# A change to a kernel

A Trainium2 kernel in raw Bass. Each change is traced through the code before it is run; then its result is given, and at the end why.

## The inputs

The reference program's inputs, by name, type and shape:

~~~text
L0_attn_X: float32 [2, 2048, 512]
L0_attn_ln_g: float32 [512]
L0_attn_ln_b: float32 [512]
L0_attn_Wq: float32 [512, 512]
L0_attn_bq: float32 [512]
L0_attn_Wk: float32 [512, 512]
L0_attn_bk: float32 [512]
L0_attn_Wv: float32 [512, 512]
L0_attn_bv: float32 [512]
L0_attn_Wo: float32 [512, 512]
L0_attn_bo: float32 [512]
L0_ffn_gate_up_packed: int32 [2816, 64]
L0_ffn_gate_up_scales: float16 [4, 2816]
L0_ffn_down_packed: int32 [512, 176]
L0_ffn_down_scales: float16 [11, 512]
~~~

## The kernel

This version passes the check below. Parts that the changes do not touch are left out, as marked.

~~~python
import concourse.bass as bass
import concourse.mybir as mybir
F32 = mybir.dt.float32
F16 = mybir.dt.float16
BF16 = mybir.dt.bfloat16
I32 = mybir.dt.int32
U16 = mybir.dt.uint16
ALU = mybir.AluOpType
ACT = mybir.ActivationFunctionType
AX = mybir.AxisListType
B, S, D, H, DH = 2, 2048, 512, 16, 32
T = B * S
I = 1408
IC = I // 128
KC = D // 128
NT = T // 512
SC = float(1.0 / (32.0 ** 0.5))
NEG = -1.0e30
XS = 256.0
HS = 256.0
PS = 64.0
BASE = 16512
# ... lines 23 to 32 left out
LAG = 9
NE = 4
class Signal:
    def __init__(self, nc, name, step=1):
        self.sem, self.step, self.n, self.turn = nc.alloc_semaphore(name), step, 0, {}
    def up(self, key=None):
        self.n += self.step
        if key is not None:
            self.turn[key] = self.n
        return self.sem, self.step
    def at(self, key):
        return self.sem, self.turn.get(key, 0)
    def now(self):
        return self.sem, self.n
    def mark(self, key):
        self.turn[key] = self.n
class Ring:
    def __init__(self, banks):
        self.banks, self.took, self.place = banks, [], {}
    def take(self, key):
        if key not in self.place:
            self.place[key] = len(self.took)
            self.took.append(key)
        n = self.place[key]
        return self.banks[n % len(self.banks)], self.took[n - len(self.banks)] if n >= len(self.banks) else None
    def of(self, key):
        return self.banks[self.place[key] % len(self.banks)]
class Eng:
    def __init__(self, e):
        self.e, self.seen = e, {}
    def wait_ge(self, sem, value):
        if self.e is not None:
            assert value > 0, sem.name
            if self.seen.get(sem.name, 0) < value:
                self.seen[sem.name] = value
                self.e.wait_ge(sem, value)
    def then_inc(self, sem, value):
        return self
    def matmul(self, *a, **k):
        return self.e.matmul(*a, **k) if self.e else self
    def transpose(self, *a, **k):
        return self.e.transpose(*a, **k) if self.e else self
    def activation(self, *a, **k):
        return self.e.activation(*a, **k) if self.e else self
    def tensor_tensor(self, *a, **k):
        return self.e.tensor_tensor(*a, **k) if self.e else self
    def tensor_scalar(self, *a, **k):
        return self.e.tensor_scalar(*a, **k) if self.e else self
    def scalar_tensor_tensor(self, *a, **k):
        return self.e.scalar_tensor_tensor(*a, **k) if self.e else self
    def tensor_copy(self, *a, **k):
        return self.e.tensor_copy(*a, **k) if self.e else self
    def reduce_max(self, *a, **k):
        return self.e.reduce_max(*a, **k) if self.e else self
    def reciprocal(self, *a, **k):
        return self.e.reciprocal(*a, **k) if self.e else self
    def bn_stats(self, *a, **k):
        return self.e.bn_stats(*a, **k) if self.e else self
    def bn_aggr(self, *a, **k):
        return self.e.bn_aggr(*a, **k) if self.e else self
    def memset(self, *a, **k):
        return self.e.memset(*a, **k) if self.e else self
    def affine_select(self, *a, **k):
        return self.e.affine_select(*a, **k) if self.e else self
    def block_transpose(self, *a):
        return self.e.transpose(*a) if self.e else self
    def dma_start(self, *a, **k):
        return self.e.dma_start(*a, **k) if self.e else self
class Prog:
    def __init__(self, nc, a):
        self.nc, self.a, self.nuid = nc, a, 0
        self.xa = nc.dram_tensor("xa", [T, D], F32).ap()
        self.xc = nc.dram_tensor("xc", [T, D], F32).ap()
        self.dg = nc.dram_tensor("dg", [IC, 128, 1024], F16).ap()
        self.dd = nc.dram_tensor("dd", [IC, 128, 2 * D], F16).ap()
        self.dk = nc.dram_tensor("dk", [32, 4 * S], F16).ap()
        bank = [nc.alloc_psum_tensor(f"ps{i}", [128, 512], F32) for i in range(2)]
        pair = [nc.alloc_psum_tensor(f"pp{i}", [128, 2, 512], F32) for i in range(3)]
# ... lines 111 to 116 left out
        self.V = self.sign("dve_step")
# ... lines 118 to 121 left out
    def at(self, shape, dt, off):
        self.nuid += 1
        return self.nc.alloc_sbuf_tensor_at(f"sb{self.nuid}", list(shape), dt, offset=BASE + off)
    def sign(self, name, step=1):
        s = Signal(self.nc, name, step)
        self.signals.append(s)
        return s
    def constants(self):
        o = 0
        def take(shape, dt, size):
            nonlocal o
            t = self.at(shape, dt, o)
            o += (size + 31) // 32 * 32
            return t
# ... lines 136 to 142 left out
        self.mv = take([128, 4, 2], F32, 32)
        self.rr = take([128, 8], F32, 32)
        self.rs, self.r4 = self.rr[:, 0:4], self.rr[:, 4:8]
        self.w8 = take([128, 3, 8], F32, 96)
        self.w4 = take([128, 3, 4], F32, 48)
# ... lines 148 to 157 left out
        self.wg = self.at([128, IC, KC, 2, 128], F16, WG0)
        self.wd = self.at([128, IC, 2, D], F16, WD0)
# ... lines 160 to 179 left out
    def attention_memory(self):
        self.qs = self.at([128, 4, 2, S], F16, QS0)
        self.ks = self.at([128, 4, 2, S], F16, C0)
        self.v = self.at([128, 16, D], F32, C0 + 32768)
        o = QS0 + 32768
        self.kp = [self.at([128, 4, S], F16, KP0), self.at([128, 4, S], F16, o)]
        self.qp = [self.at([128, 4, S], F16, o + 65536 - 49152 * i) for i in range(2)]
        self.avn = self.qs[:, :, :, :].rearrange("p g a s -> p g (a s)").bitcast(F32)
def rsqrt_dve(e, p, out, x, scale, eps, mult, w, done=None, key=None):
    V = p.V
    v, g, t = w[:, 0, :], w[:, 1, :], w[:, 2, :]
    e.wait_ge(*V.now())
    e.tensor_scalar(v, x, scale / mult ** 2, eps / mult ** 2, ALU.mult, ALU.add).then_inc(*V.up())
    yield
    e.wait_ge(*V.now())
    e.tensor_scalar(t.bitcast(I32), v.bitcast(I32), 1, None, ALU.logical_shift_right).then_inc(*V.up())
    yield
    e.wait_ge(*V.now())
    e.tensor_scalar(g.bitcast(I32), t.bitcast(I32), -1.0, float(0x5F3759DF), ALU.mult, ALU.add).then_inc(*V.up())
    yield
    for n in range(3):
        e.wait_ge(*V.now())
        e.tensor_tensor(t, g, g, ALU.mult).then_inc(*V.up())
        yield
        e.wait_ge(*V.now())
        e.scalar_tensor_tensor(t, t, -0.5, v, ALU.mult, ALU.mult).then_inc(*V.up())
        yield
        e.wait_ge(*V.now())
        e.scalar_tensor_tensor(out if n == 2 else g, t, 1.5, g, ALU.add, ALU.mult).then_inc(
            *(done.up(key) if done and n == 2 else V.up()))
        yield
def norm_dve(e, p, ready, done, key, scale=1.0, eps=1e-5):
    V = p.V
    st, mv, rs, w = p.st, p.mv, p.rs, p.w4
    for tb in range(4):
        e.wait_ge(*ready)
        e.bn_stats(st[:, tb, :], p.xb[tb][:, :]).then_inc(*V.up())
        yield
        e.wait_ge(*V.now())
        e.bn_aggr(mv[:, tb, :], st[:, tb, :]).then_inc(*V.up())
        yield
    yield from rsqrt_dve(e, p, rs[:, :], mv[:, :, 1], scale, eps, 1.0, w)
    e.wait_ge(*V.now())
    for tb in range(4):
        x = p.xb[tb][:, :]
        e.tensor_scalar(x, x, mv[:, tb, 0:1], rs[:, tb:tb + 1], ALU.subtract, ALU.mult).then_inc(*done.up((*key, tb)))
        yield
class Ffn:
    def __init__(self, p, ph):
# ... lines 229 to 233 left out
        self.dst = dst.rearrange("(n t p) d -> n t p d", t=4, p=128)
        n = f"f{ph}_"
        self.x_in, self.res_in, self.stored = (p.sign(n + x, 16) for x in ("x_in", "res_in", "stored"))
        self.normed, self.turned = p.sign(n + "normed"), p.sign(n + "turned")
        self.x1_made, self.x2_made = p.sign(n + "x1_made"), p.sign(n + "x2_made")
        self.gu_done, self.ev_act, self.ev_dve = (p.sign(n + x) for x in ("gu_done", "ev_act", "ev_dve"))
        self.added, self.silu_done, self.h_made = (p.sign(n + x) for x in ("added", "silu_done", "h_made"))
        self.h1_made, self.h2_made, self.down_done = (p.sign(n + x) for x in ("h1_made", "h2_made", "down_done"))
        self.y_copied, self.squared, self.x_out = (p.sign(n + x) for x in ("y_copied", "squared", "x_out"))
        self.isd_made, self.rms_made, self.y_scaled = (p.sign(n + x) for x in ("isd_made", "rms_made", "y_scaled"))
        self.last_h, self.last_h2 = p.sign(n + "last_h"), p.sign(n + "last_h2")
        self.final_out = p.sign(n + "final_out")
        self.ring, self.Y = Ring(p.b[0:4]), p.b[4:8]
        if self.deq:
            self.pk_in, self.sc_in, self.vec_in, self.mk_out, self.w_out = (
                p.sign(n + x, 16) for x in ("pk_in", "sc_in", "vec_in", "mk_out", "w_out"))
            self.sc_wide, self.sc_turned, self.sc_kept = (p.sign(n + x) for x in ("sc_wide", "sc_turned", "sc_kept"))
            self.widened = p.sign(n + "widened")
            self.decoded, self.scaled, self.w_turned, self.w_kept, self.wl_kept = (
                p.sign(n + x) for x in ("decoded", "scaled", "w_turned", "w_kept", "wl_kept"))
            self.vec_turned, self.vec_kept = p.sign(n + "vec_turned"), p.sign(n + "vec_kept")
        else:
            self.wg_in, self.wd_in = ([p.sign(f"{n}{x}_in{i}", 16) for i in range(IC)] for x in ("wg", "wd"))
        self.plan = list(self.order())
    def order(self):
        deq, ph = self.deq, self.ph
        if deq:
            yield "scales",
            yield from self.norm_v(0)
            yield from self.norm_a(0)
            yield "decode", 0, 99
            yield "scaled", 0
# ... lines 266 to 274 left out
        for tt in range(NT):
# ... lines 276 to 321 left out
    def norm_v(self, tt):
        return [("stat", tt, tb) for tb in range(4)] + [("isd", tt)] * 13
    def norm_a(self, tt):
        return [("apply", tt, tb) for tb in range(4)]
    def gated(self, n):
        return (self.last_h if n == NT * IC - 1 else self.h_made).at(n)
    def split(self, n):
        return (self.last_h2 if n == NT * IC - 1 else self.h2_made).at(n)
    def wide(self, m):
        return (self.scaled if m % 3 == 2 else self.widened).at(m)
    def final(self, tt):
        return self.ph == 1 and tt == NT - 1
    def finish_a(self, tt):
        return [("square", tt, tb) for tb in range(4)]
    def finish_v(self, tt):
        return [("rms", tt)] * 12
    def finish_y(self, tt):
        return [("last", tt, tb) for tb in range(4)]
    def slots(self, tt):
        out = {}
        def place(events, quarters, counts):
            events = list(events)
            for at, k in zip(quarters, counts):
                out.setdefault(at, []).extend(events[:k])
                events = events[k:]
            assert not events
        def v(*chunks):
            return [(i, c) for i in chunks for c in (0, 1)]
        def a(*chunks):
            return [(i, c) for i in chunks for c in (2, 3)]
        if tt + 1 < NT:
            first = self.deq and tt == 0
            steps = self.norm_v(tt + 1)
            place(steps[:4], v(6, 7) if first else v(1, 2), (1, 1, 1, 1))
            if tt:
                place([("roots", tt)] * 14, ((4, 0), (4, 1), (5, 0), (5, 1)), (4, 3, 4, 3))
            else:
                place(steps[4:], v(8, 9) if first else v(3, 4), (4, 2, 4, 3))
            place(self.norm_a(tt + 1), a(9, 9) if first else a(5, 6), (2, 2) if first else (1, 1, 1, 1))
        elif self.ph == 0:
            place([("ahead_norm",)] * 24, v(3, 4, 7, 8, 9, 10), (2,) * 12)
        if tt:
            place(self.finish_a(tt - 1), a(2, 3), (1, 1, 1, 1))
            if tt + 1 == NT:
                place(self.finish_v(tt - 1), v(5, 6), (4, 2, 4, 2))
            place(self.finish_y(tt - 1), a(7, 8), (1, 1, 1, 1))
        return out
    def evacuated(self, tt, i, c, u):
        by = self.ev_act if c == 0 or (c == 1 and u == 1) else self.ev_dve
        return by.at((tt, i, c, u))
    def bank_free(self, key):
        what, *at = key
        if what == "group":
            return self.evacuated(*at)
        if what == "turn":
            return self.x2_made.at(tuple(at))
        i, part = divmod(at[0], 3)
        return self.w_kept.at(at[0]) if part < 2 else self.wl_kept.at(i)
    def acc_ready(self, n, c, u):
        tt, i = divmod(n, IC)
        if c == 2 and u == 1:
            return self.added.at(n)
        return self.evacuated(tt, i, c - 1, u) if not (c == 1 and u == 1) else self.ev_act.at((tt, i, 0, 1))
def ffn_pe(e, p, f):
    ring = f.ring
    for what, *at in f.plan:
# ... lines 388 to 422 left out
        elif what == "group":
            tt, i, c, u = at
            bank, before = ring.take(("group", tt, i, c, u))
            if before:
                e.wait_ge(*f.bank_free(before))
            e.wait_ge(*f.x2_made.at((tt, c)))
            if f.deq:
                e.wait_ge(*f.w_kept.at(3 * i + u))
            else:
                e.wait_ge(*f.wg_in[i].at(0))
            w = p.wg[:, IC - 1 - i, c, u, :]
            e.matmul(bank, w, p.x1[tt % 2][:, c, :], start=True, stop=False)
            e.matmul(bank, w, p.x2[tt % 2][:, c, :], start=False, stop=True).then_inc(*f.gu_done.up((tt, i, c, u)))
        elif what == "down":
            n, tb = at
            tt, i = divmod(n, IC)
            h1, h2, y = p.h1[n % 3], p.h2[n % 3], f.Y[tb]
            c = slice(128 * tb, 128 * tb + 128)
            e.wait_ge(*f.split(n))
            if i == 0 and tt:
                e.wait_ge(*f.y_copied.at((tt - 1, tb)))
            if i == 0 and tt == 0:
                e.wait_ge(*(f.vec_kept.at(0) if f.deq else p.out.y_made.at((1, 15))))
            if f.deq:
                e.wait_ge(*f.wl_kept.at(i))
            else:
                e.wait_ge(*f.wd_in[i].at(0))
            e.matmul(y, h1[:, c], p.wd[:, i, 0, :], start=i == 0, stop=False)
            e.matmul(y, h1[:, c], p.wd[:, i, 1, :], start=False, stop=False)
            e.matmul(y, h2[:, c], p.wd[:, i, 0, :], start=False, stop=i == IC - 1).then_inc(*f.down_done.up((n, tb)))
def widen_act(e, p, f, m):
    i, part = divmod(m, 3)
    if part == 2:
        return
    o = 384 * (i % 2) + 128 * part
    e.wait_ge(p.V.sem, f.decoded.turn.get(i, 0))
    if m >= 2:
        e.wait_ge(*f.w_turned.at(m - 2))
    e.activation(p.w32[m % 2][:, :, :].rearrange("p g (q b) -> p g q b", b=4),
                 p.vv[:, :, o:o + 128].bitcast(F16).rearrange("p b (g q) -> p g q b", g=4), ACT.Copy,
                 scale=16384.0).then_inc(*f.widened.up(m))
def ffn_act(e, p, f, plan):
    for what, *at in plan:
# ... lines 466 to 487 left out
        elif what == "weight":
# ... lines 489 to 491 left out
            if part < 2:
                e.activation(p.wg[:, IC - 1 - i, :, part, :], bank.rearrange("p (g o) -> p g o", g=4), ACT.Copy).then_inc(
                    *f.w_kept.up(at[0]))
            else:
                e.activation(p.wd[:, i, 0, :], bank, ACT.Copy).then_inc(*f.w_kept.up(at[0]))
            if at[0] + 2 < 3 * IC:
                widen_act(e, p, f, at[0] + 2)
# ... lines 499 to 538 left out
        elif what == "down":
            n, tb = at
            tt, i = divmod(n, IC)
            if i == IC - 1:
                e.wait_ge(*f.down_done.at((n, tb)))
                if f.final(tt):
                    e.wait_ge(*f.squared.now())
                    e.activation(p.junk[:, :], f.Y[tb], ACT.Square, accum_out=p.ss[:, tb:tb + 1]).then_inc(
                        *f.squared.up((tt, tb)))
                    continue
                if tt:
                    e.wait_ge(*f.x_out.at((tt - 1, tb)))
                e.activation(p.ysb[tb][:, :], f.Y[tb], ACT.Copy).then_inc(*f.y_copied.up((tt, tb)))
        elif what == "apply":
            tt, tb = at
            x = p.xb[tb][:, :]
            e.wait_ge(*f.isd_made.at(tt))
            e.activation(x, x, ACT.Identity, scale=p.rs[:, tb:tb + 1], bias=p.w4[:, 0, tb:tb + 1]).then_inc(
                *f.normed.up((tt, tb)))
        elif what == "last" and at[0] < NT - 1:
            tt, tb = at
            y = p.ysb[tb][:, :]
            e.wait_ge(*f.rms_made.at(tt))
            e.activation(y, y, ACT.Copy, scale=p.r4[:, tb:tb + 1]).then_inc(*f.y_scaled.up((tt, tb)))
        elif what == "square" and not f.final(at[0]):
            tt, tb = at
            e.wait_ge(*f.y_copied.at((tt, tb)))
            if f.squared.n:
                e.wait_ge(*f.squared.now())
            e.activation(p.junk[:, :], p.ysb[tb][:, :], ACT.Square, accum_out=p.ss[:, tb:tb + 1]).then_inc(
                *f.squared.up((tt, tb)))
def decode_dve(e, p, f, i):
# ... lines 571 to 576 left out
    for m in range(5):
        if m < 4:
            e.wait_ge(*p.V.now())
            e.tensor_scalar(p.t1[m % 2][:, :], u, 12 - 4 * m, 0x8000, ALU.logical_shift_left,
                            ALU.bitwise_and).then_inc(*p.V.up())
# ... lines 582 to 594 left out
def ffn_dve(e, p, f, plan, gens):
    V = p.V
    for what, *at in plan:
        if what == "stat":
            tt, tb = at
            e.wait_ge(*f.x_in.at(tt))
            e.bn_stats(p.st[:, tb, :], p.xb[tb][:, :]).then_inc(*V.up())
            e.wait_ge(*V.now())
            e.bn_aggr(p.mv[:, tb, :], p.st[:, tb, :]).then_inc(*V.up())
        elif what == "isd":
            tt = at[0]
            if ("n", tt) not in gens:
                gens["n", tt] = isd_dve(e, p, f, tt)
            next(gens["n", tt])
        elif what == "roots":
            tt = at[0]
            if ("q", tt) not in gens:
                gens["q", tt] = roots_dve(e, p, f, tt)
            next(gens["q", tt])
        elif what == "decode":
            i, k = at
            if ("d", i) not in gens:
                gens["d", i] = decode_dve(e, p, f, i)
            for _ in range(k):
                next(gens["d", i], 0)
        elif what == "turn":
            tt, c = at
            e.wait_ge(*f.x1_made.at((tt, c)))
            if tt >= 2 and c == 0:
                e.wait_ge(*f.gu_done.at((tt - 2, IC - 1, KC - 1, 1)))
            e.scalar_tensor_tensor(p.x2[tt % 2][:, c, :], f.ring.of(("turn", tt, c)), XS, p.x1[tt % 2][:, c, :],
                                   ALU.mult, ALU.subtract).then_inc(*f.x2_made.up((tt, c)))
        elif what == "weight":
            i, part = divmod(at[0], 3)
# ... lines 629 to 632 left out
        elif what == "vectors":
            e.wait_ge(*f.vec_turned.at(0))
            e.tensor_copy(p.bias[:, :, :].rearrange("p a b -> p (a b)"), p.b[7][:, 0:16]).then_inc(*f.vec_kept.up(0))
            e.wait_ge(*f.vec_kept.now())
            e.tensor_scalar(p.bias[:, 2, :], p.bias[:, 2, :], SC, None, ALU.mult).then_inc(*f.vec_kept.up(1))
            e.tensor_scalar(p.bias[:, 0:2, :], p.bias[:, 0:2, :], PS, None, ALU.mult).then_inc(*f.vec_kept.up(2))
        elif what == "evac":
            tt, i, c, u = at
# ... lines 641 to 648 left out
            e.scalar_tensor_tensor(a, f.ring.of(("group", *at)), p.sg[:, IC * u + i, c:c + 1], a, ALU.mult,
                                   ALU.add).then_inc(*f.ev_dve.up((tt, i, c, u)))
        elif what == "settle":
            if f.ph == 1:
                for q in range(4):
                    e.wait_ge(*p.out.stored[q].at((1, 3)))
        elif what == "silu":
# ... lines 656 to 658 left out
            elif n == NT * IC - 1:
                e.wait_ge(*f.silu_done.at(n))
                e.wait_ge(*f.ev_dve.at((NT - 1, IC - 1, 3, 1)))
                e.wait_ge(*f.h2_made.at(n - 2))
                e.tensor_tensor(p.h[n % 2][:, :], p.sil[n % 2][:, :], p.acc[1][n % 3][:, :], ALU.mult).then_inc(
                    *f.last_h.up(n))
        elif what == "h2" and at[0] == NT * IC - 1:
            n = at[0]
            e.wait_ge(*f.h1_made.at(n))
            e.wait_ge(*f.down_done.at((n - 3, 3)))
            e.tensor_tensor(p.h2[n % 3][:, :], p.h[n % 2][:, :], p.h1[n % 3][:, :], ALU.subtract).then_inc(
                *f.last_h2.up(n))
        elif what == "last" and at[0] == NT - 1:
            tt, tb = at
            x = p.xr[tb][:, :]
            e.wait_ge(*f.rms_made.at(tt))
            e.wait_ge(*f.res_in.at(tt))
            e.wait_ge(*f.squared.at((tt, tb)))
            e.scalar_tensor_tensor(x, f.Y[tb] if f.ph else p.ysb[tb][:, :], p.r4[:, tb:tb + 1], x, ALU.mult, ALU.add).then_inc(
                *f.final_out.up((tt, tb)))
        elif what == "rms":
            tt = at[0]
            if ("r", tt) not in gens:
                e.wait_ge(*f.squared.at((tt, 3)))
                gens["r", tt] = rsqrt_dve(e, p, p.r4[:, :], p.ss[:, :], 1.0 / D, 1e-6, 0.5, p.w5, f.rms_made, tt)
# ... lines 684 to 689 left out
def isd_dve(e, p, f, tt):
    yield from rsqrt_dve(e, p, p.rs[:, :], p.mv[:, :, 1], 1.0, 1e-5, 1.0, p.w4)
    e.wait_ge(*p.V.now())
    e.scalar_tensor_tensor(p.w4[:, 0, :], p.mv[:, :, 0], -1.0, p.rs[:, :], ALU.mult, ALU.mult).then_inc(*f.isd_made.up(tt))
    yield
def roots_dve(e, p, f, tt):
    V = p.V
    v, g, t = p.w8[:, 0, :], p.w8[:, 1, :], p.w8[:, 2, :]
    e.wait_ge(*V.now())
    e.tensor_scalar(v[:, 0:4], p.mv[:, :, 1], 1.0, 1e-5, ALU.mult, ALU.add).then_inc(*V.up())
    yield
    e.wait_ge(*f.squared.at((tt - 1, 3)))
    e.tensor_scalar(v[:, 4:8], p.ss[:, :], 4.0 / D, 4e-6, ALU.mult, ALU.add).then_inc(*V.up())
    yield
    e.wait_ge(*V.now())
    e.tensor_scalar(t.bitcast(I32), v.bitcast(I32), 1, None, ALU.logical_shift_right).then_inc(*V.up())
    yield
    e.wait_ge(*V.now())
    e.tensor_scalar(g.bitcast(I32), t.bitcast(I32), -1.0, float(0x5F3759DF), ALU.mult, ALU.add).then_inc(*V.up())
    yield
    for n in range(3):
        e.wait_ge(*V.now())
        e.tensor_tensor(t, g, g, ALU.mult).then_inc(*V.up())
        yield
        e.wait_ge(*V.now())
        e.scalar_tensor_tensor(t, t, -0.5, v, ALU.mult, ALU.mult).then_inc(*V.up())
        yield
        e.wait_ge(*V.now())
        e.scalar_tensor_tensor(p.rr[:, :] if n == 2 else g, t, 1.5, g, ALU.add, ALU.mult).then_inc(
            *(f.rms_made.up(tt - 1) if n == 2 else V.up()))
        yield
    e.wait_ge(*f.rms_made.at(tt - 1))
    e.scalar_tensor_tensor(p.w4[:, 0, :], p.mv[:, :, 0], -1.0, p.rs[:, :], ALU.mult, ALU.mult).then_inc(
        *f.isd_made.up(tt + 1))
    yield
def gate_dve(e, p, f, n):
    e.wait_ge(*f.silu_done.at(n))
    e.wait_ge(*f.ev_dve.at((n // IC, n % IC, 3, 1)))
    if n >= 2:
        e.wait_ge(*f.h2_made.at(n - 2))
    e.tensor_tensor(p.h[n % 2][:, :], p.sil[n % 2][:, :], p.acc[1][n % 3][:, :], ALU.mult).then_inc(*f.h_made.up(n))
def constants_pool(e, p):
    c = p.set_signals
# ... lines 733 to 749 left out
    for s in range(2):
        e.wait_ge(*c.now())
        e.affine_select(out=p.marks[:, :, :], in_=p.marks[:, :, :], compare_op=ALU.not_equal, fill=1.0,
                        base=-4 * s, pattern=[[-1, 4], [0, 512]], channel_multiplier=1).then_inc(*c.up("marks"))
def halves(f, n):
    if f.deq and n < IC:
        return (slice(0, 256), (n, "half")), (slice(256, 512), n)
    return (slice(0, 512), n),
def ffn_pool(e, p, f, plan):
    for what, *at in plan:
        if what in ("scaled", "weight"):
            todo = [at[0]] if what == "scaled" else [at[0] + 2] if at[0] + 2 < 3 * IC else []
            for m in todo:
                i, part = divmod(m, 3)
                if part < 2:
                    continue
                o = 384 * (i % 2) + 128 * part
                v = p.vv[:, :, o:o + 128].bitcast(F16).rearrange("p b (g q) -> p g q b", g=4)
                s = p.sd[:, :, i].unsqueeze(2).unsqueeze(3).broadcast_to([128, 4, 32, 4])
                e.wait_ge(p.V.sem, f.decoded.turn.get(i, 0))
                e.wait_ge(*f.sc_kept.at(1))
                if m >= 2:
                    e.wait_ge(*f.w_turned.at(m - 2))
                w = p.w32[m % 2][:, :, :].rearrange("p g (q b) -> p g q b", b=4)
                for g, key in ((0, (m, "half")), (2, m)):
                    g = slice(g, g + 2)
                    e.tensor_tensor(w[:, g], v[:, g], s[:, g], ALU.mult).then_inc(*f.scaled.up(key))
        elif what == "evac":
            tt, i, c, u = at
            n = tt * IC + i
            if c == 1 and u == 1:
                a = p.acc[1][n % 3][:, :]
                e.wait_ge(*f.ev_act.at((tt, i, 1, 1)))
                for x, key in halves(f, n):
                    e.tensor_tensor(a[:, x], a[:, x], p.tmp[n % 2][:, x], ALU.add).then_inc(*f.added.up(key))
        elif what == "settle":
            if f.ph == 1:
                for q in range(4):
                    e.wait_ge(*p.out.stored[q].at((1, 3)))
        elif what == "silu":
            n = at[0]
            if not (f.deq and n < IC) and n < NT * IC - 1:
                e.wait_ge(*f.silu_done.at(n))
                e.wait_ge(*f.ev_dve.at((n // IC, n % IC, 3, 1)))
                if n >= 2:
                    e.wait_ge(*f.h2_made.at(n - 2))
                if n == IC:
                    e.wait_ge(*f.h_made.at(n - 1))
                e.tensor_tensor(p.h[n % 2][:, :], p.sil[n % 2][:, :], p.acc[1][n % 3][:, :], ALU.mult).then_inc(
                    *f.h_made.up(n))
        elif what == "last" and at[0] < NT - 1:
            tt, tb = at
            x = p.xr[tb][:, :]
            e.wait_ge(*f.y_scaled.at((tt, tb)))
            e.wait_ge(*f.res_in.at(tt))
            e.tensor_tensor(x, x, p.ysb[tb][:, :], ALU.add).then_inc(*f.x_out.up((tt, tb)))
        elif what == "h2" and at[0] < NT * IC - 1:
            n = at[0]
            e.wait_ge(*f.h1_made.at(n))
            if n >= 3:
                e.wait_ge(*f.down_done.at((n - 3, 3)))
            for x, key in halves(f, n):
                e.tensor_tensor(p.h2[n % 3][:, x], p.h[n % 2][:, x], p.h1[n % 3][:, x], ALU.subtract).then_inc(
                    *f.h2_made.up(key))
def weight_pieces(p, i):
    return ((p.wg[:, IC - 1 - i, :, :, :].rearrange("p a b c -> p (a b c)"), p.dg[i]),
            (p.wd[:, i, :, :].rearrange("p a b -> p (a b)"), p.dd[i]))
def ffn_load_sp(e, p, f, tt):
    if tt >= 1:
        e.wait_ge(*f.turned.at((tt - 1, KC - 1)))
    if f.ph == 1:
        e.wait_ge(*p.out.stored[tt % 4].at((tt // 4, 3)))
    for tb in range(4):
        e.dma_start(p.xb[tb][:, :], f.src[tt, tb]).then_inc(*f.x_in.up(tt))
# ... lines 824 to 843 left out
def ffn_sp(e, p, f, plan):
    for what, *at in plan:
# ... lines 846 to 860 left out
        elif what == "last":
            tt, tb = at
            e.wait_ge(*(f.final_out if tt == NT - 1 else f.x_out).at((tt, tb)))
            e.dma_start(f.dst[tt, tb], p.xr[tb][:, :]).then_inc(*f.stored.up(tt))
        elif what == "keep":
# ... lines 866 to 869 left out
        elif what == "ahead":
            q = p.qkv
            e.wait_ge(*f.turned.at((NT - 1, KC - 1)))
            q.load_sp(e, 0, 0)
            e.wait_ge(*f.gu_done.at((0, IC - 1, KC - 1, 1)))
            for n in (1, 0, 2):
                q.weight_sp(e, 0, n)
class Qkv:
# ... lines 878 to 890 left out
        self.w_in = [p.sign(f"q_w_in{n}", 16) for n in range(3)]
# ... lines 892 to 897 left out
    def load_sp(self, e, b, tt):
        p = self.p
        e.wait_ge(*p.f[0].stored.at(4 * b + tt))
        if tt:
            e.wait_ge(*self.turned.at((b, tt - 1, 3)))
        for tb in range(4):
            e.dma_start(p.xb[tb][:, :], self.src[b, tt, tb]).then_inc(*self.x_in.up((b, tt)))
    def weight_sp(self, e, b, n):
        w = self.p.a["L0_attn_" + ("Wq", "Wk", "Wv")[n]].rearrange("(c p) n -> p c n", p=128)
        e.dma_start(self.raw[b][n][:, :, :], w).then_inc(*self.w_in[n].up(b))
    def norm(self, e, b, tt):
        yield from norm_dve(e, self.p, self.x_in.at((b, tt)), self.normed, (b, tt), 1.0 + 1e-5, 1e-10)
    def order(self, b):
        f = self.p.f[0]
        tail = (f.finish_a(NT - 1), f.finish_v(NT - 1), f.finish_y(NT - 1)) if b == 0 else ([], [], [])
        yield "turn", 0, 0
        yield "turn", 0, 1
        yield "split", 1, 0
        yield "turn", 0, 2
        yield "turn", 0, 3
        yield "split", 0, 0
        yield "load", 1
        yield "split", 1, 1
        yield "split", 0, 1
        yield "split", 1, 2
        yield "split", 1, 3
        yield "split", 0, 2
        yield "split", 0, 3
        if b == 0:
            yield from (("split", 2, c) for c in range(KC))
        yield from (("tail", x) for x in tail[0])
        if b == 0:
            yield from [("norm", 1)] * 8
        beside = {1: [("tail", x) for x in tail[1] + tail[2]] + [("norm", 1)] * 8}
        if b:
            beside.update({4: [("split", 2, 0), ("split", 2, 1)], 5: [("split", 2, 2)], 6: [("split", 2, 3)]})
        for tt in range(4):
            norms = 24 if tt < 3 else 0
            if tt == 3:
                yield "stack", 0
            for g in range(8 if tt < 3 else 2):
                yield "features", tt, g // 2, 1 - g % 2
                if tt == 0:
                    yield from beside.get(g, ())
                    norms -= (8 if b else 16) if g == 1 else 0
                for _ in range(4):
                    if norms:
                        norms -= 1
                        yield "norm", tt + 1
            if tt < 3:
                for tb in range(4):
                    yield "values", tt, tb
                    yield "turn", tt + 1, tb
            if tt < 2:
                yield "load", tt + 2
    def bank_free(self, b, key):
        what, *at = key
        if what == "features":
            return self.q_wide.at((b, *at))
        return self.v_made.at((b, *at))
def qkv_project(e, p, b, tt, key, lh, ll, rh, rl):
    q = p.qkv
    bank, before = q.ring[b].take(key)
# ... lines 961 to 971 left out
def values_pe(e, p, b, tt, tb):
    q, i, c0 = p.qkv, tt % 2, slice(128 * tb, 128 * tb + 128)
    e.wait_ge(*q.wl_made.at((b, 2, 3)))
    yield from qkv_project(e, p, b, tt, ("values", tt, tb), lambda c: q.xh[i][:, c, c0], lambda c: q.xl[i][:, c, c0],
                           lambda c: q.wh[2][:, c, :], lambda c: q.wl[2][:, c, :])
def features_pe(e, p, b, tt, f, n):
    q, i, fs = p.qkv, tt % 2, slice(128 * f, 128 * f + 128)
    e.wait_ge(*q.wl_made.at((b, n, f)))
    yield from qkv_project(e, p, b, tt, ("features", tt, f, n), lambda c: q.wh[n][:, c, fs],
                           lambda c: q.wl[n][:, c, fs], lambda c: q.xh[i][:, c, :], lambda c: q.xl[i][:, c, :])
def qkv_pe(e, p, b):
    q = p.qkv
    for what, *at in q.order(b):
        if what == "turn":
# ... lines 986 to 989 left out
            elif b == 0:
                e.wait_ge(*p.f[0].ev_dve.at((NT - 1, IC - 1, KC - 1, 1)))
            else:
                e.wait_ge(*p.out.y_made.at((0, 15)))
# ... lines 994 to 997 left out
        elif what == "features":
            tt, f, n = at
            if tt == 0 and f == 0 and n == 1:
                if b == 0:
                    e.wait_ge(*p.f[0].y_copied.at((NT - 1, 3)))
                else:
                    e.wait_ge(*p.out.y_made.at((0, 15)))
# ... lines 1005 to 1009 left out
def qkv_act(e, p, b):
    q = p.qkv
    for what, *at in q.order(b):
# ... lines 1013 to 1022 left out
        elif what == "split":
            n, f = at
            x = slice(128 * f, 128 * f + 128)
            e.wait_ge(*q.w_in[n].at(b))
            if n == 2 and b:
                for s in p.out.stored[0:2]:
# ... lines 1029 to 1034 left out
def features_act(e, p, b, tt, f, n):
    q = p.qkv
    s = (4 * tt + f) * 2 + 1 - n
    e.wait_ge(*q.proj_done.at((b, "features", tt, f, n)))
    if s >= 2:
        e.wait_ge(*q.q_lo.at((b, *divmod(s // 2 - 1, 4), n)))
    e.activation(q.q32[s % 2][:, :], q.ring[b].of(("features", tt, f, n)), ACT.Identity,
                 scale=(SC if n == 0 else 1.0) / PS ** 2, bias=p.bias[:, 2 + n, f:f + 1]).then_inc(
        *q.q_wide.up((b, tt, f, n)))
def qkv_dve(e, p, b):
    q = p.qkv
    gens = {}
    for what, *at in q.order(b):
        if what == "turn":
# ... lines 1049 to 1058 left out
            e.tensor_copy(q.xh[i][:, c, :], q.xnt[c % 2][:, :]).then_inc(*q.xh_made.up((b, tt, c)))
            e.wait_ge(*q.xh_made.now())
            e.tensor_tensor(q.xl[i][:, c, :], q.xnt[c % 2][:, :], q.xh[i][:, c, :], ALU.subtract).then_inc(
                *q.xl_made.up((b, tt, c)))
# ... lines 1063 to 1078 left out
def features_dve(e, p, b, tt, f, n):
    q = p.qkv
    s = ((4 * tt + f) * 2 + 1 - n) % 2
    e.wait_ge(*q.q_wide.at((b, tt, f, n)))
    if b == 0 and f == 2:
        e.wait_ge(*p.f[0].final_out.at((NT - 1, 0)))
    if b and tt == 0 and f == 0 and n == 1:
        e.wait_ge(*q.wl_made.at((b, 0, 3)))
    e.tensor_copy((p.qs, p.ks)[n][:, f, 0, 512 * tt:512 * tt + 512], q.q32[s][:, :]).then_inc(
        *q.q_hi.up((b, tt, f, n)))
def values_dve(e, p, b, tt, tb):
    q = p.qkv
    e.wait_ge(*q.proj_done.at((b, "values", tt, tb)))
    e.scalar_tensor_tensor(p.v[:, 4 * tt + tb, :], q.ring[b].of(("values", tt, tb)), 1.0 / PS ** 2, p.bvb[:, :], ALU.mult,
                           ALU.add).then_inc(*q.v_made.up((b, tt, tb)))
def qkv_pool(e, p, b):
    q = p.qkv
    for what, *at in q.order(b):
        if what == "tail":
            ffn_pool(e, p, p.f[0], at)
        elif what == "features":
            features_pool(e, p, b, *at)
def features_pool(e, p, b, tt, f, n):
    q = p.qkv
    s = ((4 * tt + f) * 2 + 1 - n) % 2
    dst, ts = (p.qs, p.ks)[n], slice(512 * tt, 512 * tt + 512)
    e.wait_ge(*q.q_hi.at((b, tt, f, n)))
    e.tensor_tensor(dst[:, f, 1, ts], q.q32[s][:, :], dst[:, f, 0, ts], ALU.subtract).then_inc(
        *q.q_lo.up((b, tt, f, n)))
def qkv_sp(e, p, b):
    q = p.qkv
    for what, *at in q.order(b):
        if what == "load":
            q.load_sp(e, b, at[0])
        elif what == "tail":
            ffn_sp(e, p, p.f[0], at)
        elif what == "stack":
            p.att.stack_sp(e, b, 0, slice(0, 1536), "first")
# ... lines 1117 to 1142 left out
    def place(self, n):
        g = 3 * len(self.steps) // 4
        if n < g:
            return n % NE, n - NE
        i = (n - g) % (NE + 2)
        return i, n - NE - 2 if n >= g + NE + 2 else g - NE + i if i < NE else None
    def offset(self, n):
        hg, qt, kt = self.steps[n]
        return max(0, kt - 4 * qt) * 128
# ... lines 1152 to 1172 left out
    def last_step(self, hg):
        return 40 * hg + 39
    def max_units(self):
        for hg in range(4):
            for qt in range(4):
                for qb in range(4):
                    nj = (4, 2, 1, 1)[qb]
                    units = [(j, 1, ck) for j in range(4) for ck in range(qt)]
                    units += [(j, nj, qt) for j in range(0, 4, nj)]
                    for j0, many, ck in sorted(units):
                        k0, k1 = 512 * ck, min(512 * ck + 512, 512 * qt + 128 * qb + 128)
                        yield ("max", hg, qt, qb, j0, many, ck), many, k1 - k0
                yield ("combine", hg, qt), 0, 0
                yield ("rows", hg, qt), 0, 0
# ... lines 1187 to 1355 left out
    def sum_up(self, out, parts, n):
        out.append(("total", n))
        hg, qt, kt = self.steps[n]
        if kt == 4 * qt + 3:
            parts += [("invert", hg, qt, c) for c in range(3)] + [("none",)] * 4 + [("level", hg, qt)]
class Banks:
    def __init__(self):
        self.where, self.before, self.last = {}, {}, {}
    def put(self, key, bank):
        self.where[key], self.before[key] = bank, self.last.get(bank)
        self.last[bank] = key
def att_bank_wait(e, p, b, key):
    t, before = p.att, p.att.banks[b].before[key]
# ... lines 1369 to 1382 left out
def att_pe(e, p, b):
    t, q = p.att, p.qkv
    AV, RS = p.b[6], p.b[7]
# ... lines 1386 to 1462 left out
def att_act(e, p, b):
# ... lines 1464 to 1470 left out
    for what, *at in t.plan[b]:
# ... lines 1472 to 1484 left out
        elif what == "score":
# ... lines 1486 to 1494 left out
            else:
                e.wait_ge(*p.qkv.proj_done.at((b, "values", 3, 3)))
            e.activation(t.E[place][:, j, off:512], p.b[r][:, off:512], ACT.Exp).then_inc(
                *t.exp_done.up((b, n, j)))
        elif what == "weigh":
# ... lines 1500 to 1511 left out
def att_dve(e, p, b):
    t = p.att
    for what, *at in t.plan[b]:
# ... lines 1515 to 1528 left out
        elif what == "combine":
            hg, qt = at
            g = (4 * hg + qt) % 2
            e.wait_ge(*t.max_red.now())
            if 4 * hg + qt >= 2:
                e.wait_ge(*t.row_done.at((b, *divmod(4 * hg + qt - 2, 4))))
# ... lines 1535 to 1545 left out
def invert_dve(e, p, b, hg, qt, c):
    t, V = p.att, p.V
    if c == 0:
        e.wait_ge(*t.sum_done.at((b, 40 * hg + (4, 12, 24, 40)[qt] - 1)))
        e.wait_ge(*V.now())
        e.block_transpose(t.sums[:, :], p.b[7]).then_inc(*t.inverted.up((b, hg, qt, 0)))
    elif c == 1:
# ... lines 1553 to 1561 left out
def add_steps(e, p, b, n, made, many=2):
    t, off = p.att, p.att.offset(n)
    for h in range(4 // many):
        c = slice(many * h, many * h + many)
        e.wait_ge(*t.av_done.at((b, n - 1)))
        e.wait_ge(*t.exp_done.at((b, n, many * h + many - 1)))
        x = t.E[t.place(n - 1)[0]][:, c, off:512]
        e.tensor_tensor(x, x, t.E[t.place(n)[0]][:, c, off:512], ALU.add).then_inc(*made.up((b, n, h)))
def att_pool(e, p, b):
    t = p.att
    for what, *at in t.plan[b]:
# ... lines 1573 to 1580 left out
        elif what == "level":
# ... lines 1582 to 1584 left out
            e.wait_ge(*t.av_kept.at((b, hg, qt)))
            e.tensor_tensor(x, x, t.rec[:, :], ALU.mult).then_inc(*t.normed.up((b, hg, qt)))
        elif what == "wo_split":
            out_wo_pool(e, p, b, at[0])
        elif what == "av_split":
            out_split_low(e, p, b, *at, p.out.low_made)
def att_sp(e, p, b):
    t = p.att
    for what, *at in t.plan[b]:
        if what == "stack":
            t.stack_sp(e, b, at[0], slice(0 if at[0] else 1536, S))
        elif what == "rows":
# ... lines 1597 to 1600 left out
            if s.n:
                e.wait_ge(*s.now())
            e.wait_ge(*t.row_kept.at((b, hg, qt)))
            for j in range(1, 4):
# ... lines 1605 to 1620 left out
        self.w_in = p.sign("o_w_in", 16)
# ... lines 1622 to 1627 left out
    def beside(self, b):
        return [0, 0, 0] + [2] * 12 + [99]
def out_wo_act(e, p, b, c):
    o = p.out
    e.wait_ge(*o.w_in.at(b))
    e.activation(o.wraw[:, c, :], o.wraw[:, c, :], ACT.Copy, scale=PS).then_inc(*o.wh_made.up())
    e.wait_ge(*o.wh_made.now())
    e.activation(o.wh[:, c, :], o.wraw[:, c, :], ACT.Copy).then_inc(*o.wh_made.up((b, c)))
def out_wo_pool(e, p, b, c):
    o = p.out
    e.wait_ge(*o.wh_made.at((b, c)))
    e.tensor_tensor(o.wl[:, c, :], o.wraw[:, c, :], o.wh[:, c, :], ALU.subtract).then_inc(*o.low_made.up((b, "w", c)))
def out_split_act(e, p, b, q, c):
    o = p.out
    e.wait_ge(*p.att.normed.at((b, c, q)))
    if q >= 2:
        e.wait_ge(*o.done.at((b, 4 * (q - 2) + 3)))
    elif q == 1:
        e.wait_ge(*p.att.exp_done.at((b, 159, 3)))
    else:
        e.wait_ge(*p.att.exp_done.at((b, p.att.last_step(2), 3)))
    e.activation(o.ah[q % 2][:, c, :], p.avn[:, c, 512 * q:512 * q + 512], ACT.Copy).then_inc(*o.ah_made.up((b, q, c)))
def out_split_low(e, p, b, q, c, made):
    o = p.out
    e.wait_ge(*o.ah_made.at((b, q, c)))
    e.tensor_tensor(o.al[q % 2][:, c, :], p.avn[:, c, 512 * q:512 * q + 512], o.ah[q % 2][:, c, :],
                    ALU.subtract).then_inc(*made.up((b, q, c)))
# ... lines 1655 to 1674 left out
def out_act(e, p, b):
    for n in range(0, 12, 4):
        for c in range(KC):
            out_split_act(e, p, b, n // 4 + 1, c)
    if b:
        e.wait_ge(*p.f[0].squared.at((NT - 1, 3)))
        e.activation(p.ss[:, :], p.ss[:, :], ACT.Silu, scale=0.0).then_inc(*p.f[1].squared.up("table"))
def out_dve(e, p, b):
    o = p.out
    beside = p.qkv.norm(e, 1, 0) if b == 0 else norm_dve(e, p, p.f[1].x_in.at(0), p.f[1].normed, (0,))
    for n in range(16):
# ... lines 1686 to 1691 left out
        e.wait_ge(*o.biased.at((b, n)))
        e.scalar_tensor_tensor(x, p.b[n % 8], 1.0 / PS ** 2, x, ALU.mult, ALU.add).then_inc(*o.y_made.up((b, n)))
        for _ in range(o.beside(b)[n]):
            next(beside, 0)
def out_pool(e, p, b):
    o = p.out
    for n in range(16):
        x = o.xr[b][n][:, :]
        e.wait_ge(*o.x_in[n // 4].at(b))
        e.tensor_tensor(x, x, p.bob[:, :], ALU.add).then_inc(*o.biased.up((b, n)))
def out_sp(e, p, b):
    o, t, f = p.out, p.att, p.f[1]
# ... lines 1704 to 1721 left out
    pieces = [(i, u) for i in range(IC) for u in range(2)]
    for n in range(16):
        if b == 1:
            for i, u in pieces[2 * n:2 * n + 2]:
                load_piece_sp(e, p, f, i, u)
        e.wait_ge(*o.y_made.at((b, n)))
        e.dma_start(o.dst[b, n // 4, n % 4], o.xr[b][n][:, :]).then_inc(*o.stored[n // 4].up((b, 3)))
def load_piece_sp(e, p, f, i, u):
    s, d = weight_pieces(p, i)[u]
    e.dma_start(s, d).then_inc(*(f.wg_in, f.wd_in)[u][i].up(0))
def tensor_program(e, p):
    ffn_pe(e, p, p.f[0])
    for b in range(B):
        qkv_pe(e, p, b)
        att_pe(e, p, b)
        out_pe(e, p, b)
    ffn_pe(e, p, p.f[1])
def vector_program(e, p):
    ffn_dve(e, p, p.f[0], p.f[0].plan, {})
    for b in range(B):
        qkv_dve(e, p, b)
        att_dve(e, p, b)
        out_dve(e, p, b)
    ffn_dve(e, p, p.f[1], p.f[1].plan, {})
def scalar_program(e, p):
    ffn_act(e, p, p.f[0], p.f[0].plan)
    for b in range(B):
        qkv_act(e, p, b)
        att_act(e, p, b)
        out_act(e, p, b)
    ffn_act(e, p, p.f[1], p.f[1].plan)
def gpsimd_program(e, p):
    constants_pool(e, p)
    ffn_pool(e, p, p.f[0], p.f[0].plan)
    for b in range(B):
        qkv_pool(e, p, b)
        att_pool(e, p, b)
        out_pool(e, p, b)
    ffn_pool(e, p, p.f[1], p.f[1].plan)
def sync_program(e, p):
    first_sp(e, p, p.f[0])
    ffn_sp(e, p, p.f[0], p.f[0].plan)
    for b in range(B):
        qkv_sp(e, p, b)
        att_sp(e, p, b)
        out_sp(e, p, b)
    ffn_sp(e, p, p.f[1], p.f[1].plan)
    e.wait_ge(*p.f[1].stored.at(NT - 1))
def program(nc, a):
    p = Prog(nc, a)
# ... lines 1772 to 1777 left out
        def _(e):
            sync_program(Eng(e), p)
        @block.tensor
        def _(e):
            tensor_program(Eng(e), p)
        @block.vector
        def _(e):
            vector_program(Eng(e), p)
        @block.scalar
        def _(e):
            scalar_program(Eng(e), p)
        @block.gpsimd
        def _(e):
            gpsimd_program(Eng(e), p)
_INS = ["L0_attn_X", "L0_attn_ln_g", "L0_attn_ln_b", "L0_attn_Wq", "L0_attn_bq", "L0_attn_Wk", "L0_attn_bk",
        "L0_attn_Wv", "L0_attn_bv", "L0_attn_Wo", "L0_attn_bo", "L0_ffn_gate_up_packed", "L0_ffn_gate_up_scales",
        "L0_ffn_down_packed", "L0_ffn_down_scales"]
def kernel(**inputs):
# ... lines 1796 to 1800 left out
    for name in _INS:
        x = np.ascontiguousarray(inputs[name])
        arrays[name] = x
        a[name] = nc.dram_tensor(name, x.shape, mybir.dt.from_np(x.dtype), kind="ExternalInput").ap()
    a["out"] = nc.dram_tensor("out", (B, S, D), F32, kind="ExternalOutput").ap()
# ... lines 1806 to 1809 left out
~~~

## The check

Each version is built for the chip and then run in the instruction-level simulator with its race detector on. The run must end, and the outputs must be finite and agree with the reference within bounds. A version can fail by a data race, a semaphore race, a deadlock, NaN or inf, wrong values, a read of memory that it has not written, or a refusal by the build. The simulator fills memory that was never written with NaN and refuses most reads of bytes that still belong to an earlier tile.

## Change 1, to the kernel above

~~~diff
--- before.py
+++ after.py
@@ -240,6 +240,7 @@
         self.added, self.silu_done, self.h_made = (p.sign(n + x) for x in ("added", "silu_done", "h_made"))
         self.h1_made, self.h2_made, self.down_done = (p.sign(n + x) for x in ("h1_made", "h2_made", "down_done"))
         self.y_copied, self.squared, self.x_out = (p.sign(n + x) for x in ("y_copied", "squared", "x_out"))
+        self.guessed, self.rooted = p.sign(n + "guessed"), p.sign(n + "rooted")
         self.isd_made, self.rms_made, self.y_scaled = (p.sign(n + x) for x in ("isd_made", "rms_made", "y_scaled"))
         self.last_h, self.last_h2 = p.sign(n + "last_h"), p.sign(n + "last_h2")
         self.final_out = p.sign(n + "final_out")
@@ -354,7 +355,7 @@
             steps = self.norm_v(tt + 1)
             place(steps[:4], v(6, 7) if first else v(1, 2), (1, 1, 1, 1))
             if tt:
-                place([("roots", tt)] * 14, ((4, 0), (4, 1), (5, 0), (5, 1)), (4, 3, 4, 3))
+                place([("roots", tt)] * 17, ((3, 0), (3, 1), (3, 2), (4, 0), (4, 1), (4, 2), (4, 3), (5, 0), (5, 1)), (2, 1, 1, 2, 2, 2, 2, 3, 2))
             else:
                 place(steps[4:], v(8, 9) if first else v(3, 4), (4, 2, 4, 3))
             place(self.norm_a(tt + 1), a(9, 9) if first else a(5, 6), (2, 2) if first else (1, 1, 1, 1))
@@ -610,7 +611,7 @@
             tt = at[0]
             if ("q", tt) not in gens:
                 gens["q", tt] = roots_dve(e, p, f, tt)
-            next(gens["q", tt])
+            next(gens["q", tt], 0)
         elif what == "decode":
             i, k = at
             if ("d", i) not in gens:
@@ -705,22 +706,35 @@
     e.tensor_scalar(t.bitcast(I32), v.bitcast(I32), 1, None, ALU.logical_shift_right).then_inc(*V.up())
     yield
     e.wait_ge(*V.now())
-    e.tensor_scalar(g.bitcast(I32), t.bitcast(I32), -1.0, float(0x5F3759DF), ALU.mult, ALU.add).then_inc(*V.up())
+    e.tensor_scalar(g.bitcast(I32), t.bitcast(I32), -1.0, float(0x5F3759DF), ALU.mult, ALU.add).then_inc(
+        *f.guessed.up(tt))
     yield
+def roots_pool(e, p, f, tt):
+    R = f.rooted
+    v, g, t = p.w8[:, 0, :], p.w8[:, 1, :], p.w8[:, 2, :]
+    e.wait_ge(*f.guessed.at(tt))
+    e.tensor_scalar(v, v, -0.5, None, ALU.mult).then_inc(*R.up())
+    e.tensor_tensor(t, g, g, ALU.mult).then_inc(*R.up())
     for n in range(3):
-        e.wait_ge(*V.now())
-        e.tensor_tensor(t, g, g, ALU.mult).then_inc(*V.up())
+        e.wait_ge(*R.now())
+        e.tensor_tensor(t, t, v, ALU.mult).then_inc(*R.up())
         yield
-        e.wait_ge(*V.now())
-        e.scalar_tensor_tensor(t, t, -0.5, v, ALU.mult, ALU.mult).then_inc(*V.up())
+        e.wait_ge(*R.now())
+        e.tensor_scalar(t, t, 1.5, None, ALU.add).then_inc(*R.up())
         yield
-        e.wait_ge(*V.now())
-        e.scalar_tensor_tensor(p.rr[:, :] if n == 2 else g, t, 1.5, g, ALU.add, ALU.mult).then_inc(
-            *(f.rms_made.up(tt - 1) if n == 2 else V.up()))
+        e.wait_ge(*R.now())
+        e.tensor_tensor(p.rr[:, :] if n == 2 else g, t, g, ALU.mult).then_inc(
+            *(f.rms_made.up(tt - 1) if n == 2 else R.up()))
+        if n < 2:
+            yield
+            e.wait_ge(*R.now())
+            e.tensor_tensor(t, g, g, ALU.mult).then_inc(*R.up())
         yield
     e.wait_ge(*f.rms_made.at(tt - 1))
-    e.scalar_tensor_tensor(p.w4[:, 0, :], p.mv[:, :, 0], -1.0, p.rs[:, :], ALU.mult, ALU.mult).then_inc(
-        *f.isd_made.up(tt + 1))
+    e.tensor_scalar(t[:, 0:4], p.mv[:, :, 0], -1.0, None, ALU.mult).then_inc(*R.up())
+    yield
+    e.wait_ge(*R.now())
+    e.tensor_tensor(p.w4[:, 0, :], t[:, 0:4], p.rs[:, :], ALU.mult).then_inc(*f.isd_made.up(tt + 1))
     yield
 def gate_dve(e, p, f, n):
     e.wait_ge(*f.silu_done.at(n))
@@ -756,6 +770,7 @@
         return (slice(0, 256), (n, "half")), (slice(256, 512), n)
     return (slice(0, 512), n),
 def ffn_pool(e, p, f, plan):
+    roots = {}
     for what, *at in plan:
         if what in ("scaled", "weight"):
             todo = [at[0]] if what == "scaled" else [at[0] + 2] if at[0] + 2 < 3 * IC else []
@@ -797,6 +812,13 @@
                     e.wait_ge(*f.h_made.at(n - 1))
                 e.tensor_tensor(p.h[n % 2][:, :], p.sil[n % 2][:, :], p.acc[1][n % 3][:, :], ALU.mult).then_inc(
                     *f.h_made.up(n))
+        elif what == "roots":
+            tt = at[0]
+            if tt not in roots:
+                roots[tt] = [4, roots_pool(e, p, f, tt)]
+            roots[tt][0] -= 1
+            if roots[tt][0] < 0:
+                next(roots[tt][1])
         elif what == "last" and at[0] < NT - 1:
             tt, tb = at
             x = p.xr[tb][:, :]
~~~

### Trace

1. The diff, in order.
 - `Ffn.__init__`: two new semaphores per phase, `guessed` and `rooted`, step 1.
 - `slots`: "roots" goes from 14 events in 4 places to 17 events in 9 places, counts (2,1,1,2,2,2,2,3,2).
 - `ffn_dve`: `next(gens["q", tt], 0)` tolerates exhaustion.
 - `roots_dve`: keeps its first four instructions; the last one now raises `guessed` under key tt instead of `V`.
 - `roots_pool`: new, on GpSimd. It works in `p.w8`, writes `p.rr` and `p.w4[:, 0, :]`, and raises `rooted`, `rms_made` (key tt-1) and `isd_made` (key tt+1).
 - `ffn_pool`: a `roots` dictionary and a branch that skips four events, then advances the generator.

2. Event counts. 2+1+1+2+2+2+2+3+2 = 17, so `assert not events` holds. The DVE generator yields 4 times, after v[0:4], v[4:8], the shift and the guess; events 5 to 17 return 0 or finish it. The counter on Pool starts at 4 and goes negative at event 5, so 13 `next` calls are made. Yields in `roots_pool`: n=0 gives 4 (product, add, g, square), n=1 gives 4, n=2 gives 3, then one after the `-1.0` product and one after `isd_made`: 13. No StopIteration arises and nothing is left unissued.

3. Does the arithmetic still form the same roots? v becomes -0.5v once. Each trip forms t = g·g·(-0.5v), adds 1.5, then multiplies by g; at n=2 the product goes to `p.rr`. That is the removed recurrence. The bias is (-mean)·rs, as before. Values are equivalent.

4. Operands. Every Pool operand is an SBUF slice: `w8`, `mv`, `rr`, `w4`. The Trainium skill's PSUM page bars GpSimd from PSUM, and none is touched. Types are F32 with `mult` and `add` only; the integer shift stays on DVE. The operands are legal.

5. Are reads on Pool ordered after the DVE writes? The v writes raise `V`, the shift waits `V.now()`, and the guess waits `V.now()` and raises `guessed`. Pool waits `f.guessed.at(tt)`, so v, t and g are complete. The first two Pool instructions are independent (v→v and g→t), and the first loop trip waits `R.now()`, covering both. Later trips wait `R.now()` before every dependent step. The local chain closes.

6. Can Pool overwrite `rr` or `w4` while ScalarE still reads the previous tile's scale? For tt=1, apply(1) reads them. The load of tile 2 waits `f.turned.at((1, KC-1))`, `stat` waits `x_in`, and the roots chain follows the stats through `V`. The turning follows apply, so the readers are done before `guessed` rises.

7. Now the counts of semaphores that have changed producer. `Signal.up` does `self.n += self.step` and stores `self.turn[key] = self.n` when the code is traced, not when it runs. The printed block bodies trace a whole engine at a time: sync, tensor, vector, scalar, gpsimd. Lines 1772-1777 of `program` are left out, so the preliminary pass is not seen. The surviving code fixes the order: `h_made` is raised by DVE in `gate_dve` and later by Pool for n >= IC, with `if n == IC: e.wait_ge(*f.h_made.at(n - 1))`; that numbering fits vector before gpsimd. A final DVE product after Pool's uses a separate signal, `last_h`, in keeping with whole-engine numbering.

8. `isd_made` under that numbering. In phase 0 the DVE raises keys 0 and 1 through `isd_dve`, giving values 1 and 2. Pool then raises keys 2 to 7 as 3 to 8. At run time the DVE's two come first, because step 6 orders apply(1), which waits on key 1, before Pool's first. This signal is consistent.

9. `rms_made` under that numbering. NT = 4096 // 512 = 8. Roots run for tt = 1..6, so Pool raises keys 0 to 5. The DVE still raises key 6: `if tt + 1 == NT: place(self.finish_v(tt - 1), ...)` at tt=7 puts 12 `rms` events, and `rsqrt_dve(..., p.w5, f.rms_made, tt)` ups with `done.up(key)`. The phase's tail `finish_v(NT - 1)` yields key 7 as well, although its DVE dispatch lies in left-out lines. Vector traced first: key 6 gets 1, and key 7 gets 2 if dispatched there. Gpsimd traced after: key 0 gets at least 2, with the tail 3, and key 5 gets 8. At run time key 0 is the first increment, and it leaves the semaphore at 1.

10. Who meets that first? In `roots_pool` for tt=1, n=2 raises `rms_made`, bringing the count to 1. Later comes `e.wait_ge(*f.rms_made.at(tt - 1))`, for 3 (at least 2). `Eng.seen` holds nothing for this semaphore, so the wait is really emitted. Pool's own next increment, key 1, lies behind it on the same in-order queue. Only the DVE's key 6 or 7 could lift the count.

11. Can the DVE reach key 6 while Pool stands there? `isd_made.at(2)` is raised by Pool's instruction after the stuck wait. ScalarE's apply(2) does `e.wait_ge(*f.isd_made.at(tt))` and stalls. Without apply(2), tile 2 is not normalised or turned, `x2_made` for tile 2 never rises, and PE's "group" for tt=2 stops at `e.wait_ge(*f.x2_made.at((tt, c)))`. Key 6 needs `f.squared.at((6, 3))`, hence `y_copied` of tile 6, hence down products of tile 6. These lie behind tile 2 on every queue. The cycle is Pool → DVE key 6 → PE tile 6 → ScalarE apply(2) → Pool.

12. Does another reader escape it? ScalarE's "last" for tile 0 also waits `f.rms_made.at(0)` and is stuck at the same number. In the former code all eight increments were on DVE in time order, so keys 0 to 7 were 1 to 8; the move to Pool broke that. Phase 1 would have the same fault, but is never reached.

13. Could a semaphore race be reported earlier? The mixed DVE and Pool increments of `rms_made` are unsound, yet the DVE's increments need progress past the cycle, so no run brings both to a wait. Steps 5 and 6 order the new memory accesses before that point. The certain and first failure is Pool waiting for ever on `rms_made` in tile 1 of phase 0. The forecast is a deadlock.

Verdict before the run: it deadlocks (chance of passing: 4 in 100).

### Result

The version deadlocked.

~~~text
DeadlockException: Deadlock detected!
simulate(): machine quiescent with 47 timeline(s) still parked — deadlock:
  core 0 I-18903: parked on SemWait { wait: SyncWait { sync_type: semaphore, id: 110, ant_name: Some("f0_ev_act"), wait_mode: sem_ge_imm, wait_value: Some(53), wait_reg: None }, receive_overhead_ns: 7 }
  core 0 I-1996: parked on SemWait { wait: SyncWait { sync_type: semaphore, id: 110, ant_name: Some("f0_ev_act"), wait_mode: sem_ge_imm, wait_value: Some(52), wait_reg: None }, receive_overhead_ns: 29 }
~~~

## Trying a fix

Steps 9 to 11 hold. `f0_ev_act` rises three times per chunk, 33 per tile, so 52 and 53 belong to tile 1, chunk 6, behind ScalarE's apply(2) in chunk 5. One repair is to number Pool's keys 0 to 5 apart from DVE's; `rooted`, raised only by Pool, can do it.

~~~diff
--- before.py
+++ after.py
@@ -560,5 +560,5 @@
             tt, tb = at
             y = p.ysb[tb][:, :]
-            e.wait_ge(*f.rms_made.at(tt))
+            e.wait_ge(*(f.rooted if tt < NT - 2 else f.rms_made).at(tt))
             e.activation(y, y, ACT.Copy, scale=p.r4[:, tb:tb + 1]).then_inc(*f.y_scaled.up((tt, tb)))
         elif what == "square" and not f.final(at[0]):
@@ -725,5 +725,5 @@
         e.wait_ge(*R.now())
         e.tensor_tensor(p.rr[:, :] if n == 2 else g, t, g, ALU.mult).then_inc(
-            *(f.rms_made.up(tt - 1) if n == 2 else R.up()))
+            *R.up(tt - 1 if n == 2 else None))
         if n < 2:
             yield
@@ -731,5 +731,5 @@
             e.tensor_tensor(t, g, g, ALU.mult).then_inc(*R.up())
         yield
-    e.wait_ge(*f.rms_made.at(tt - 1))
+    e.wait_ge(*R.at(tt - 1))
     e.tensor_scalar(t[:, 0:4], p.mv[:, :, 0], -1.0, None, ALU.mult).then_inc(*R.up())
     yield
~~~

Pool now counts keys 0 to 5 in its own issue order, and `rms_made` keeps only DVE's keys 6 and 7. ScalarE picks the signal by tile, with no added semaphore. The `isd_made` counts stay in run order, and later `rooted` increments follow waits on the earlier ones. A left-out reader of an early `rms_made` key, or a race beyond tile 1 that the deadlock hid, is the remaining risk; both look unlikely. Chance of passing: 88 in 100.

The patched version passed the check.

The run confirms that the renumbered waits can be met (the patched version was not run on a chip). The patch cures the fault and gives up nothing of the change. "Steps 9 to 11 hold" is too wide: step 11's 'PE's "group" for tt=2 stops' places the stall a tile late. That `rms_made` "keeps only DVE's keys 6 and 7" rests partly on left-out dispatch lines. `isd_made` still has two producers, in matching order.

## Why change 1 failed

The deciding rule comes from the code: `Signal.up` fixes each wait value in tracing order, while the semaphore counts increments as they run. Before the change DVE raised every `rms_made` key, so the two orders were one. A chip would hang too: the code's wait value cannot be reached and the engines' queues are in order (not run).

The trace in hindsight. The forecast was right, by the right cause. Steps 9 and 10 decided it.

Step 11 is false in 'PE's "group" for tt=2 stops': the first "apply" of tile 2 sits in tile 1's slot (5, 2), so the stall already falls in tile 1, group 6. Step 12 is false in "is stuck at the same number": ScalarE's "last" for tile 0 is in slots (7, 2) to (8, 3), behind the parked "apply", and is never reached.

Steps 7 and 9 rested on the left-out lines of `program` and of the tail dispatch; the two results agree with that order. The patched version separates the mixed producers of `rms_made` in step 13 and leaves those of `isd_made`, which step 8 had found consistent. Step 6 left the readers of `r4` unexamined.

To carry over. When some increments of a semaphore move to another engine, number all of them in tracing order and again in running order. If the two differ, a wait can ask for a count that only later work would supply, or be met before the work that it stands for is done.
